# A change to a kernel

A Trainium2 kernel in raw Bass. Each change is traced through the code before it is run; then its result is given, and at the end why.

## The inputs

From the reference program:

~~~python
kernel_name = 'mk_macaron_d2_jaxref_r8_13ceb9'
~~~

The reference program's inputs, by name, type and shape:

~~~text
L0_attn_x: float32 [8, 256, 128]
L0_attn_w_qkv: float32 [384, 128]
L0_attn_b_qkv: float32 [384]
L0_attn_w_lepe: float32 [128, 1, 3]
L0_attn_b_lepe: float32 [128]
L0_ffn_router_w: float32 [64, 128]
L0_ffn_w_gate: float32 [64, 128, 96]
L0_ffn_w_up: float32 [64, 128, 96]
L0_ffn_w_down: float32 [64, 96, 128]
L0_ffn_ws_gate_up: float32 [128, 192]
L0_ffn_ws_down: float32 [96, 128]
L1_attn_Wq: float32 [128, 1024]
L1_attn_bq: float32 [1024]
L1_attn_Wk: float32 [128, 1024]
L1_attn_Wv: float32 [128, 1024]
L1_attn_Wproj: float32 [1024, 128]
L1_attn_bproj: float32 [128]
L1_attn_Wr: float32 [128, 160]
L1_attn_br: float32 [160]
L1_attn_b_nd: float32 [10, 128]
L1_ffn_Wg: float32 [128, 8]
L1_ffn_bg: float32 [8]
L1_ffn_W1: float32 [8, 128, 512]
L1_ffn_b1: float32 [8, 512]
L1_ffn_W2: float32 [8, 512, 128]
L1_ffn_b2: float32 [8, 128]
~~~

## The kernel

This version passes the check below. Parts that the changes do not touch are left out, as marked.

~~~python
from contextlib import ExitStack
import numpy as np
import concourse.bass as bass
from concourse import mybir
F32 = mybir.dt.float32
BF16 = mybir.dt.bfloat16
I32 = mybir.dt.int32
F32R = mybir.dt.float32r
ALU = mybir.AluOpType
ACT = mybir.ActivationFunctionType
AX = mybir.AxisListType
ds = bass.ds
P = 128
BATCH = 8
SEQ = 256
TOKENS = BATCH * SEQ
TILES = TOKENS // P
BLOCK = 512
EPS = 1e-5
E0, TOP0, F0, CAPACITY = 64, 8, 96, 64
# ... lines 21 to 23 left out
    def __init__(self, sem, start=0):
        self.sem, self.n = sem, start
    def on(self, ins):
        self.n += 1
        ins.then_inc(self.sem, 1)
        return self.n
class Core:
# ... lines 31 to 40 stand in the diff
    nc, ctx = core.nc, core.ctx
    core.x = ctx.enter_context(nc.sbuf_tensor("x", [P, TILES, P], F32))
    core.ident = ctx.enter_context(nc.sbuf_tensor("ident", [P, P], F32))
    core.identb = ctx.enter_context(nc.sbuf_tensor("identb", [P, P], BF16))
    core.tri = ctx.enter_context(nc.sbuf_tensor("tri", [P, P], BF16))
    core.ones = ctx.enter_context(nc.sbuf_tensor("ones", [P, P], BF16))
    core.psum = ctx.enter_context(nc.psum_tensor("psum", [P, 8, 512], F32))
    core.bank = [core.psum[:, i, :] for i in range(8)]
    core.const_filled = core.sem("const_filled")
    core.const_ready = core.sem("const_ready")
    def pool(eng):
        eng.memset(core.ident[:, :], 0.0).then_inc(core.const_filled, 1)
        eng.memset(core.identb[:, :], 0.0).then_inc(core.const_filled, 1)
        eng.memset(core.tri[:, :], 1.0).then_inc(core.const_filled, 1)
        eng.memset(core.ones[:, :], 1.0).then_inc(core.const_ready, 1)
        eng.wait_ge(core.const_filled, 3)
        for m in (core.ident, core.identb):
            eng.affine_select(out=m[:, :], in_=m[:, :], compare_op=ALU.not_equal, fill=1.0,
                              base=0, pattern=[[-1, P]], channel_multiplier=1).then_inc(core.const_ready, 1)
        eng.affine_select(out=core.tri[:, :], in_=core.tri[:, :], compare_op=ALU.is_ge, fill=0.0,
                          base=0, pattern=[[1, P]], channel_multiplier=-1).then_inc(core.const_ready, 1)
    return pool
class LayerNorm:
    def __init__(self, core, ctx, name):
        nc = core.nc
        self.core = core
        sb = lambda n, s, d=F32: ctx.enter_context(nc.sbuf_tensor(f"{name}_{n}", s, d))
        self.xn = sb("xn", [P, TILES, P])
        self.xnT = sb("xnT", [P, TOKENS])
# ... lines 70 to 79 left out
        self.xn_ready = core.sem(f"{name}_xn_ready")
        self.turned = core.sem(f"{name}_turned")
        self.xnT_ready = core.sem(f"{name}_xnT_ready")
    def vector(self, dve):
        c = Chain(self.chain)
        def step(ins):
            dve.wait_ge(c.sem, c.on(ins))
# ... lines 87 to 94 left out
        dve.tensor_scalar(ve, self.mean_var[:, :, 1], EPS, None, ALU.add).then_inc(self.var_ready, 1)
# ... lines 96 to 101 left out
        for t in range(TILES):
            dve.tensor_scalar(self.xn[:, t, :], x[:, t, :], self.mean_var[:, t, 0:1], self.rstd[:, t:t + 1],
                              ALU.subtract, ALU.mult).then_inc(self.xn_ready, 1)
    def tensor(self, pe):
        for t in range(TILES):
            pe.wait_ge(self.xn_ready, t + 1)
# ... lines 108 to 111 left out
    def scalar(self, act):
        act.wait_ge(self.var_ready, 1)
        act.activation(self.std[:, :], self.ve[:, :], ACT.Sqrt).then_inc(self.std_ready, 1)
        for q in range(4):
            act.wait_ge(self.turned, q + 1)
            act.activation(self.xnT[:, 512 * q:512 * q + 512], self.ps[q][:, :], ACT.Copy).then_inc(self.xnT_ready, 1)
# ... lines 118 to 126 left out
def mixture_one(core, name, ctx, w):
    nc = core.nc
    sb = lambda n, s, d=F32: ctx.enter_context(nc.sbuf_tensor(f"{name}_{n}", s, d))
    ln = LayerNorm(core, ctx, name)
    bank = core.bank
    NB = TOKENS // BLOCK
    SLOTS = 2
# ... lines 134 to 152 left out
    weight = sb("weight", [P, TILES, E1])
    wrest = sb("wrest", [P, TILES, E1])
    wpart = sb("wpart", [P, TILES, W3], BF16)
# ... lines 156 to 167 left out
    sem = lambda n: core.sem(f"{name}_{n}")
    loaded = sem("loaded")
# ... lines 170 to 196 left out
    def sync(sp):
        sp.dma_start(wg[:, :], w["Wg"]).then_inc(loaded, 16)
        sp.dma_start(bg[:, :], w["bg"].unsqueeze(0).to_broadcast([P, E1])).then_inc(loaded, 16)
        sp.dma_start(b1[:, :, :], w["b1"]).then_inc(loaded, 16)
        for i in range(3):
            sp.dma_start(b2[E1 * i:E1 * i + E1, :], w["b2"]).then_inc(loaded, 16)
# ... lines 203 to 208 left out
    def gpsimd(pool):
# ... lines 210 to 214 left out
        pool.affine_select(out=lower[:, :, :], in_=lower[:, :, :], compare_op=ALU.is_gt, fill=0.0,
                           base=0, pattern=[[1, E1], [-1, E1]], channel_multiplier=0).then_inc(consts, 1)
        for i in range(3):
            pool.wait_ge(filled, 2 + i)
            pool.affine_select(out=select[:, :, :], in_=select[:, :, :], compare_op=ALU.not_equal, fill=1.0,
                               base=-E1 * i, pattern=[[-1, E1], [0, P]], channel_multiplier=1).then_inc(filled, 1)
        for e in range(E1):
            pool.wait_ge(w_high, e + 1)
            for full, high, low in ((w1, w1h, w1l), (w2, w2h, w2l)):
                rest_part(pool, low[:, e, :], full[:, e % RAW, :], high[:, e, :]).then_inc(w_rest, 1)
        def rest(b, e):
# ... lines 226 to 236 left out
    def tensor(pe):
        ln.tensor(pe)
        pe.wait_ge(loaded, 6 * 16)
        for q in range(4):
            pe.wait_ge(ln.xnT_ready, q + 1)
# ... lines 242 to 253 left out
        def spread(b, e):
            pe.wait_ge(h_weighted, b * (E1 * FC1) + (e * FC1 + FC1))
            pe.matmul(ps_w[e % 2], select[:, e, :], wT[:, ds(b * BLOCK, BLOCK)], start=True, stop=True).then_inc(w_spread, 1)
# ... lines 257 to 270 left out
        def turn(b):
            pe.wait_ge(y_copied, b + 2)
            pe.wait_ge(y_added, b + 1)
            for t in range(4):
                last = pe.transpose(ps_t[:, P * t:P * t + P], yT[:, P * t:P * t + P], core.ident[:, :])
            last.then_inc(y_turned, 1)
        pe.sem_inc(relu_done, 4)
        pe.sem_inc(down_done, SLOTS)
        pe.sem_inc(h_weighted, 2 * FC1)
        pe.sem_inc(y_copied, 1)
        pe.sem_inc(y_turned, 1)
        pe.sem_inc(y_added, 1)
# ... lines 283 to 309 left out
    def scalar(act):
        def copy(out, in_):
            return act.activation(out, in_, ACT.Copy)
        def high_parts(experts):
            for e in experts:
                act.wait_ge(w_loaded[e], 32)
                high_part(copy, w1h[:, e, :], w1[:, e % RAW, :])
                high_part(copy, w2h[:, e, :], w2[:, e % RAW, :]).then_inc(w_high, 1)
        ln.scalar(act)
        act.wait_ge(ln.xnT_ready, 4)
        high_part(copy, xh[:, :], ln.xnT[:, :]).then_inc(x_cut, 1)
# ... lines 321 to 329 left out
        def copy_out(b):
            act.wait_ge(down_done, b * E1 + (E1 + SLOTS))
            act.wait_ge(y_turned, b + 1)
            act.activation(yT[:, :], ps_y, ACT.Copy).then_inc(y_copied, 1)
# ... lines 334 to 337 left out
        for q in range(4):
            act.wait_ge(wT_turned, q + 1)
            act.activation(wT[0:W3, BLOCK * q:BLOCK * q + BLOCK], bank[4 + q].bitcast(BF16)[0:W3, 0:BLOCK],
                           ACT.Copy).then_inc(wT_ready, 1)
# ... lines 342 to 348 left out
    def vector(dve):
        ln.vector(dve)
        c_ = Chain(chain)
        def step(ins):
            dve.wait_ge(c_.sem, c_.on(ins))
# ... lines 354 to 359 left out
        dve.tensor_tensor(logit[:, :, :], logit[:, :, :], bcast(total, E1), ALU.subtract).then_inc(shifted, 1)
        dve.wait_ge(x_cut, 1)
        rest_part(dve, xl[:, :], ln.xnT[:, :], xh[:, :]).then_inc(x_cut, 1)
# ... lines 363 to 381 left out
        dve.wait_ge(loaded, 6 * 16)
        for value, rest, parts in (
                (weight[:, :, :], wrest[:, :, :], [wpart[:, :, E1 * i:E1 * i + E1] for i in range(3)]),
                (b2[:, :], b2rest[:, :], [b2part[0:W3, i, :] for i in range(3)])):
# ... lines 386 to 389 left out
        dve.sem_inc(weights_ready, 1)
        def weigh_and_cut(b, e):
            at = b * (E1 * FC1)
            dve.wait_ge(w_spread, b * E1 + (e + 1))
            def weigh(c):
                dve.wait_ge(relu_done, at + (e * FC1 + c + 5))
                hc = h[:, e % SLOTS, c, :]
                dve.tensor_tensor(hc, hc, ps_w[e % 2], ALU.mult).then_inc(h_weighted, 1)
            def cut(c):
                dve.wait_ge(h_weighted, at + (e * FC1 + c + 1 + 2 * FC1))
                high_part(dve.tensor_copy, hh[:, e % SLOTS, c, :], h[:, e % SLOTS, c, :]).then_inc(h_high, 1)
            weigh(0)
            for c in range(FC1):
                if c + 1 < FC1:
                    weigh(c + 1)
                cut(c)
            dve.wait_ge(h_high, at + (e * FC1 + FC1))
            c = FC1 - 1
            rest_part(dve, hl[:, e % SLOTS, c, :], h[:, e % SLOTS, c, :], hh[:, e % SLOTS, c, :]).then_inc(rest_dve, 1)
        def add(b):
            dve.wait_ge(y_turned, b + 2)
            xb = core.x[:, ds(b * 4, 4), :]
            dve.tensor_tensor(xb, xb, ps_t.rearrange("p (t n) -> p t n", n=P), ALU.add).then_inc(y_added, 1)
        for e in range(LAG):
            weigh_and_cut(0, e)
        def block(b, first, last):
            for e in range(E1):
                if not last or e + LAG < E1:
                    weigh_and_cut(*following(b, e))
                if e == 0 and not first:
                    add(b - 1)
        block(0, True, False)
        with dve.Fori(0, NB - 2) as i:
            block(i + 1, False, False)
        block(NB - 1, False, True)
        add(NB - 1)
    return dict(sync=sync, gpsimd=gpsimd, tensor=tensor, scalar=scalar, vector=vector)
def mixture_zero(core, name, ctx, w):
    nc = core.nc
    sb = lambda n, s, d=F32: ctx.enter_context(nc.sbuf_tensor(f"{name}_{n}", s, d))
    ln = LayerNorm(core, ctx, name)
    bank = core.bank
    PAIRS = E0 // 2
    WP = 4
    WE = 4
    WSLOTS = 10
    QUADS = E0 // WE
    CE = BLOCK // CAPACITY
# ... lines 438 to 447 stand in the diff
    repl = sb("repl", [P, TILES, E0])
    mask = sb("mask", [P, TILES, E0], BF16)
    weight = sb("weight", [P, TILES, E0])
    base = sb("base", [P, TILES, E0])
    place = sb("place", [P, TILES + 1, E0], BF16)
# ... lines 453 to 469 stand in the diff
    hidden = sb("hidden", [P, 2, 2, F0])
    hiddenT = sb("hiddenT", [F0, 2, 2 * P])
    YRING = 2
    ys = sb("ys", [P, YRING * WP, P])
# ... lines 474 to 481 stand in the diff
    exp_done = sem("exp_done")
    mask_ready = sem("mask_ready")
    counted = sem("counted")
    chain = sem("chain")
    count_ready = sem("count_ready")
    weights_ready = sem("weights_ready")
    rounded = sem("rounded")
    cut = sem("cut")
    sh_gu = sem("sh_gu")
    sh_silu = sem("sh_silu")
    sh_h = sem("sh_h")
    sh_y = sem("sh_y")
    sh_added = sem("sh_added")
    s_made = [sem(f"s_made{i}") for i in range(2)]
# ... lines 496 to 502 stand in the diff
    h_ready = sem("h_ready")
    h_turned = sem("h_turned")
    hT_ready = sem("hT_ready")
    y_done = sem("y_done")
# ... lines 507 to 520 stand in the diff
        return bank[5 + q % 2][0:F0, 0:2 * P]
    def ys_group(g):
        return ys[:, WP * (g % YRING):WP * (g % YRING) + WP, :]
    def y_bank(g):
        return bank[2 + g % 2]
    def sync(sp):
        sp.dma_start(wr[:, :], w["router"]).then_inc(loaded, 16)
        sp.dma_start(wsgu[:, :], w["ws_gate_up"]).then_inc(loaded, 16)
        sp.dma_start(wsd[:, :], w["ws_down"]).then_inc(loaded, 16)
# ... lines 530 to 535 stand in the diff
            sp.dma_start(wd[s][:, :, :], w["down"][:, WE * q:WE * q + WE, :]).then_inc(w_loaded[s], 16)
# ... lines 537 to 546 stand in the diff
            rest_part(pool, ypart[:, p, 1, :], ys_group(g), ypart[:, p, 0, :]).then_inc(y_cut, 1)
    def tensor(pe):
        ln.tensor(pe)
        pe.wait_ge(loaded, 64)
        for q in range(4):
            pe.wait_ge(ln.xnT_ready, q + 1)
            for i in range(4 * q, 4 * q + 4):
                last = pe.matmul(bank[4 + i // 8][:, E0 * (i % 8):E0 * (i % 8) + E0], ln.xnT[:, P * i:P * i + P],
                                 wr[:, :], start=True, stop=True)
        last.then_inc(logits_done, 1)
        def shared(q):
            gate, up = bank[2 * (q % 2)], bank[2 * (q % 2) + 1]
            xq = ln.xnT[:, BLOCK * q:BLOCK * q + BLOCK]
# ... lines 560 to 576 left out
            m = mask[:, 8 * h:8 * h + 8, :].rearrange("p t e -> p (t e)")
            pe.matmul(bank[4 + h], core.tri[:, :], m, start=True, stop=True)
            last = pe.matmul(bank[6 + h], core.ones[:, :], m, start=True, stop=True)
        last.then_inc(counted, 1)
        shared_out(2)
        shared(3)
# ... lines 583 to 618 stand in the diff
            for j in range(2):
                for i in range(2):
                    at = P * (2 * q + j) + CAPACITY * i
                    last = pe.matmul(gate_up_bank(q)[CAPACITY * i:CAPACITY * i + CAPACITY, j, :],
                                     XT[:, at:at + CAPACITY], wgu[s][:, 2 * j + i, :], start=True, stop=True)
            last.then_inc(gu_done, 1)
        def turn_hidden(q):
# ... lines 626 to 628 left out
            for j in range(2):
                last = pe.transpose(turned_bank(q)[:, P * j:P * j + P], hidden[:, q % 2, j, :], core.ident[:, :])
            last.then_inc(h_turned, 1)
        def down(q):
            g = q // 2
            pe.wait_ge(hT_ready, q + 1)
            if q % 2 == 0 and g >= 2:
                pe.wait_ge(ys_ready, g - 1)
            for j in range(2):
                for i in range(2):
                    at = P * (2 * (q % 2) + j)
                    last = pe.matmul(y_bank(g)[CAPACITY * i:CAPACITY * i + CAPACITY, at:at + P],
# ... lines 641 to 718 stand in the diff
            act.activation(gate[:, q % 2, :, :], gate_up_bank(q)[:, :, 0:F0], ACT.Silu).then_inc(silu_done, 1)
            if q >= 4 and q % 2 == 0:
# ... lines 721 to 731 stand in the diff
        def step(ins):
            dve.wait_ge(c.sem, c.on(ins))
        def shared_hidden(q):
            dve.wait_ge(sh_silu, q + 1)
            if q >= 2:
                dve.wait_ge(sh_y, q - 1)
            dve.tensor_tensor(hT[:, q % 2, :], act_s[:, q % 2, :], bank[2 * (q % 2) + 1][0:F0, :],
                              ALU.mult).then_inc(sh_h, 1)
        def shared_add(q):
            dve.wait_ge(sh_y, q + 1)
# ... lines 742 to 747 stand in the diff
            lg = bank[4 + h].rearrange("p (t e) -> p t e", e=E0)
            step(dve.tensor_reduce(most[:, 8 * h:8 * h + 8], lg, AX.X, ALU.max))
            step(dve.tensor_tensor(ex[:, 8 * h:8 * h + 8, :], lg, bcast(most[:, 8 * h:8 * h + 8], E0), ALU.subtract))
        dve.sem_inc(shifted, 1)
        dve.wait_ge(exp_done, 1)
        for i in range(TILES):
# ... lines 754 to 760 left out
        dve.sem_inc(mask_ready, 1)
        shared_hidden(1)
        shared_add(0)
        step(dve.scalar_tensor_tensor(weight[:, :, :], repl[:, :, :], 0.0, ex[:, :, :], ALU.is_lt, ALU.mult))
        step(dve.tensor_reduce(den, top[:, :, :], AX.X, ALU.add))
        step(dve.reciprocal(den, den))
        step(dve.tensor_scalar(den, den, 0.5, None, ALU.mult))
        step(dve.tensor_tensor(weight[:, :, :], weight[:, :, :], bcast(den, E0), ALU.mult))
        dve.sem_inc(weights_ready, 1)
        shared_hidden(2)
        shared_add(1)
        dve.wait_ge(counted, 1)
        step(dve.memset(base[:, 0, :], 0.0))
        for i in range(TILES - 1):
            tot = bank[6 + i // 8][:, E0 * (i % 8):E0 * (i % 8) + E0]
# ... lines 776 to 782 stand in the diff
        for h in range(2):
            cum = bank[4 + h].rearrange("p (t e) -> p t e", e=E0)
            bh = base[:, 8 * h:8 * h + 8, :]
            step(dve.tensor_tensor(bh, bh, cum, ALU.add))
        step(dve.scalar_tensor_tensor(base[:, :, :], base[:, :, :], float(CAPACITY), base[:, :, :], ALU.is_le, ALU.mult))
        step(dve.tensor_tensor(place[:, 0:TILES, :], base[:, :, :], mask[:, :, :], ALU.mult))
        dve.sem_inc(count_ready, 1)
        shared_add(3)
# ... lines 791 to 815 stand in the diff
                dve.wait_ge(h_turned, q - 1)
            dve.tensor_tensor(hidden[:, q % 2, :, :], gate[:, q % 2, :, :], gate_up_bank(q)[:, :, F0:2 * F0],
                              ALU.mult).then_inc(h_ready, 1)
        def take_turned(q):
            dve.wait_ge(h_turned, q + 1)
# ... lines 821 to 823 left out
        def take_outputs(g):
            dve.wait_ge(y_done, 2 * g + 2)
            p = slice(WP * g, WP * g + WP)
            if g >= YRING:
                dve.wait_ge(y_cut, g - YRING + 1)
            dve.tensor_tensor(ys_group(g), y_bank(g).rearrange("p (q n) -> p q n", n=P), bcast(wslot[:, p], P),
                              ALU.mult).then_inc(ys_ready, 1)
        for q in range(QUADS + 1):
            if q < QUADS:
                take_hidden(q)
            if q >= 1:
                take_turned(q - 1)
# ... lines 836 to 856 stand in the diff
VW = 32
def attention_zero(core, name, ctx, w):
    nc = core.nc
    sb = lambda n, s, d=F32: ctx.enter_context(nc.sbuf_tensor(f"{name}_{n}", s, d))
    ln = LayerNorm(core, ctx, name)
    bank = core.bank
    SCALE = float(1.0 / np.sqrt(D0))
# ... lines 864 to 874 left out
    rest = sb("rest", [P, 2, 4, P])
    part = [sb(f"part{i}", [P, 2, TILES, P], BF16) for i in range(3)]
    V = sb("V", [P, TILES, P])
    vT = sb("vT", [P, BLOCK])
    lT = sb("lT", [P, TOKENS])
# ... lines 880 to 891 left out
    loaded = core.sem(f"{name}_loaded")
# ... lines 893 to 901 left out
    rounded = core.sem(f"{name}_rounded")
# ... lines 903 to 907 left out
    st_ready = core.sem(f"{name}_st_ready")
# ... lines 909 to 926 left out
    def sync(sp):
        sp.dma_start(wqkv[:, :, :], w["w_qkv"]).then_inc(loaded, 16)
        sp.dma_start(bqkv[:, :, :], w["b_qkv"].unsqueeze(0).to_broadcast([P, 3, P])).then_inc(loaded, 16)
        sp.dma_start(bv[:, :], w["b_v"]).then_inc(loaded, 16)
        sp.dma_start(wl[:, :], w["w_lepe"]).then_inc(loaded, 16)
        sp.dma_start(bl[:, :], w["b_lepe"]).then_inc(loaded, 16)
        sp.dma_start(cos[:, :, :], w["rope_cos"]).then_inc(loaded, 16)
        sp.dma_start(sin[:, :, :], w["rope_sin"]).then_inc(loaded, 16)
    def gpsimd(pool):
# ... lines 936 to 944 left out
        pool.affine_select(out=select[:, :, :], in_=select[:, :, :], compare_op=ALU.not_equal, fill=1.0, base=0,
                           pattern=[[-1, H0], [0, P]], channel_multiplier=1).then_inc(filled, 1)
        pool.wait_ge(filled, 8)
        pool.affine_select(out=select[:, :, :], in_=select[:, :, :], compare_op=ALU.not_equal, fill=1.0, base=-H0,
                           pattern=[[-1, H0], [0, P]], channel_multiplier=1).then_inc(consts, 1)
        pool.wait_ge(consts, 4)
        pool.wait_ge(loaded, 7 * 16)
        for q in range(4):
            for i, out in enumerate((rest[:, :, :, :], part[2][:, :, 4 * q:4 * q + 4, :])):
                pool.wait_ge(rounded, 2 * q + (i + 1))
                rounds = part[i][:, :, 4 * q:4 * q + 4, :]
                before = (z, rest)[i]
# ... lines 957 to 987 left out
    def tensor(pe):
        def turn_stack(b, s, v, ahead=1):
# ... lines 990 to 993 left out
            if v >= ahead or ahead == 1:
                pe.wait_ge(st_ready, b * UNITS + (v + 2 - ahead))
# ... lines 996 to 1000 left out
        def scores_by_query(b, s, m):
            h, qt = 2 * (m // 2), m % 2
            if h % HG == 0 and qt == 0:
                pe.wait_ge(st_ready, b * UNITS + (2 * (h // HG) + 3))
# ... lines 1005 to 1076 left out
        pe.wait_ge(loaded, 7 * 16)
        for q in range(4):
            pe.wait_ge(ln.xnT_ready, q + 1)
            if q:
                pe.wait_ge(qkv_read, q)
            for i in range(3):
                for t in range(4):
                    at = P * (4 * q + t)
# ... lines 1085 to 1091 left out
            if q == 3:
                pe.wait_ge(ln.xnT_ready, 4)
                pe.sem_inc(st_ready, 1)
# ... lines 1095 to 1098 left out
        pe.sem_inc(max_done, 1)
        pe.sem_inc(p_ready, 2)
        pe.sem_inc(pv_done, 2)
        pe.sem_inc(o_ready, 1)
        pe.sem_inc(o_added, 1)
        pe.sem_inc(l_added, 1)
        pe.sem_inc(shift_ready, 1)
        pe.wait_ge(st_ready, UNITS + 1)
# ... lines 1107 to 1116 left out
    def scalar(act):
        def copy(out, in_):
            return act.activation(out, in_, ACT.Copy)
        def take_turned(b, s, v, ahead=1):
# ... lines 1121 to 1123 left out
            copy(turned[s][a][:, HG * g:HG * g + HG, :],
                 out.rearrange("p (h n) -> p h n", n=SEQ)).then_inc(st_ready, 1)
# ... lines 1126 to 1136 left out
        for q in range(4):
# ... lines 1138 to 1143 left out
            act.activation(part[0][:, :, 4 * q:4 * q + 4, :], z[:, :, :, :], ACT.Copy).then_inc(rounded, 1)
            act.wait_ge(rest_ready, 2 * q + 1)
            act.activation(part[1][:, :, 4 * q:4 * q + 4, :], rest[:, :, :, :], ACT.Copy).then_inc(rounded, 1)
# ... lines 1147 to 1158 left out
    def vector(dve):
        ln.vector(dve)
        c = Chain(chain)
        def step(ins):
            dve.wait_ge(c.sem, c.on(ins))
        dve.wait_ge(loaded, 7 * 16)
        for q in range(4):
# ... lines 1166 to 1174 left out
            dve.sem_inc(qkv_read, 1)
# ... lines 1176 to 1185 left out
            dve.sem_inc(vT_ready, 1)
# ... lines 1187 to 1202 left out
            dve.sem_inc(rot_ready, 1)
# ... lines 1204 to 1210 left out
        def split_maxima(b, s):
# ... lines 1212 to 1215 left out
            dve.tensor_tensor(mparts[:, :, H0:2 * H0], negmax[:, :, :], mparts[:, :, 0:H0],
                              ALU.subtract).then_inc(parts_ready, 1)
# ... lines 1218 to 1220 left out
        def add_convolution(b):
            dve.wait_ge(l_turned, b + 1)
            xb = core.x[:, ds(b * 2, 2), :]
            dve.tensor_tensor(xb, xb, bank[7][:, 0:SEQ].rearrange("p (t n) -> p t n", n=P), ALU.add).then_inc(l_added, 1)
# ... lines 1225 to 1227 left out
        def finish_group(b, s, g):
# ... lines 1229 to 1232 left out
            dve.tensor_tensor(attn[:, :, :, :], o[:, :, :, 0:D0], bcast(rden[:, :, :], D0), ALU.mult).then_inc(o_scaled, 1)
# ... lines 1234 to 1236 left out
            xg = core.x[:, ds(b * 2, 2), HG * D0 * g:HG * D0 * g + HG * D0]
            dve.tensor_tensor(xg, xg, attn[:, :, :, :].rearrange("p t j d -> p t (j d)"), ALU.add).then_inc(o_added, 1)
# ... lines 1239 to 1272 left out
def attention_one(core, name, ctx, w):
    nc = core.nc
    sb = lambda n, s, d=F32: ctx.enter_context(nc.sbuf_tensor(f"{name}_{n}", s, d))
    ln = LayerNorm(core, ctx, name)
    bank = core.bank
# ... lines 1278 to 1299 left out
    SLOTS = 4
# ... lines 1301 to 1305 left out
    sums = sb("sums", [P, SLOTS, 2])
# ... lines 1307 to 1316 left out
    loaded = core.sem(f"{name}_loaded")
# ... lines 1318 to 1346 left out
    def at(b, kind):
# ... lines 1348 to 1393 left out
    def gpsimd(pool):
# ... lines 1395 to 1401 left out
        def split(b):
            if b >= 2:
                pool.wait_ge(piece_done, (b - 1) * PIECES)
            full, high, rest = ln.xnT[:, SEQ * b:SEQ * b + SEQ], xs[0][:, b % 2, :], xs[1][:, b % 2, :]
# ... lines 1406 to 1422 left out
    def tensor(pe):
# ... lines 1424 to 1426 left out
        def piece(b, kind):
# ... lines 1428 to 1451 left out
            else:
                t, half = j // 2, j % 2
# ... lines 1454 to 1479 left out
        def turn(b, c):
            for i in range(2):
                n = b * H1 + 2 * c + i
                pe.wait_ge(pn_ready, n + 1)
                if n >= 2:
                    pe.wait_ge(pT_ready, n - 1)
                for j in range(3):
                    last = pe.transpose(bank[2 + i][:, P * j:P * j + P], pr[:, n % SLOTS, P * j:P * j + P],
                                        core.ident[:, :])
                last.then_inc(p_turned, 1)
        def values(b, c):
# ... lines 1491 to 1500 left out
            for kt, keys, queries in ((0, slice(0, SEQ), slice(0, SEQ)), (1, slice(SEQ, 3 * P), slice(P, SEQ))):
                for i in range(2):
                    h = 2 * c + i
                    last = pe.matmul(o[D1 * i:D1 * i + D1, queries], V[s][:, kt, D1 * h:D1 * h + D1],
                                     PT[:, (2 * m + i) % TSLOTS, keys], start=(kt == 0), stop=(kt == 1),
                                     skip_group_check=True)
# ... lines 1507 to 1534 left out
    def store_piece(eng, is_act, b, kind):
# ... lines 1536 to 1539 left out
        copy = (lambda dst, src: eng.activation(dst, src, ACT.Copy)) if is_act else eng.tensor_copy
# ... lines 1541 to 1545 left out
        elif which == "G":
            q, c, half = j // 4, (j % 4) // 2, j % 2
# ... lines 1548 to 1557 left out
        else:
            t, half = j // 2, j % 2
# ... lines 1560 to 1569 left out
        for raw, parts in cuts:
# ... lines 1571 to 1606 left out
    def vector(dve):
# ... lines 1608 to 1610 left out
        for i, (raw, parts) in enumerate(cuts):
# ... lines 1612 to 1617 left out
        def logits(b, h):
# ... lines 1619 to 1625 left out
            S = bank[h % 2]
# ... lines 1627 to 1638 left out
        def add(b):
# ... lines 1640 to 1658 left out
        core = Core(nc, ctx)
# ... lines 1660 to 1718 left out
    step = np.exp(np.arange(0, D0, 2, dtype=np.float32) * np.float32(-np.log(10000.0) / D0))
# ... lines 1720 to 1748 left out
    for name, value in laid.items():
# ... lines 1750 to 1755 left out
~~~

## The check

Each version is built for the chip and then run in the instruction-level simulator with its race detector on. The run must end, and the outputs must be finite and agree with the reference within bounds. A version can fail by a data race, a semaphore race, a deadlock, NaN or inf, wrong values, a read of memory that it has not written, or a refusal by the build. The simulator fills memory that was never written with NaN and refuses most reads of bytes that still belong to an earlier tile.

## Change 1, to the kernel above

~~~diff
--- before.py
+++ after.py
@@ -31,10 +31,15 @@
     def __init__(self, nc, ctx):
         self.nc, self.ctx = nc, ctx
         self.stage_sems = []
+        self.indirect_sems = [ctx.enter_context(nc.semaphore(f"indirect{i}")) for i in range(8)]
     def sem(self, name):
         s = self.ctx.enter_context(self.nc.semaphore(name))
         self.stage_sems.append(s)
         return s
+    def indirect(self, n):
+        own = self.indirect_sems[:n]
+        self.stage_sems.extend(own)
+        return own
 def bcast(ap, n):
     return ap.unsqueeze(len(ap.shape)).to_broadcast(list(ap.shape) + [n])
 def constants(core):
@@ -438,10 +443,12 @@
     CHUNKS = E0 // CE
     HALF = CHUNKS // 2
     RING = 4
+    GROUP = 4
     wr = sb("wr", [P, E0])
     wsgu = sb("wsgu", [P, 2 * F0])
     wsd = sb("wsd", [F0, P])
     number = sb("number", [P, CAPACITY])
+    numbers = sb("numbers", [P, CAPACITY, CE], BF16)
     wgu = [sb(f"wgu{i}", [P, WE, 2 * F0]) for i in range(WSLOTS)]
     wd = [sb(f"wd{i}", [F0, WE, P]) for i in range(WSLOTS)]
     ex = sb("ex", [P, TILES, E0])
@@ -453,17 +460,21 @@
     top = sb("top", [P, TILES, TOP0])
     col = sb("col", [P, 2, TILES])
     room = sb("room", [1, 2, TILES])
-    count_f = sb("count_f", [1, 1])
-    count = sb("count", [1, 1], I32)
+    count_f = sb("count_f", [1, 2])
+    count = sb("count", [1, 2], I32)
+    tokens = sb("tokens", [P, GROUP * P])
+    token_f = sb("token_f", [P, PAIRS])
     zeros = sb("zeros", [P, BLOCK], BF16)
-    xpart = sb("xpart", [P, 3, TILES, P], BF16)
-    xrest = sb("xrest", [P, TILES, P])
-    wpart = sb("wpart", [P, TILES, E0, 3], BF16)
+    COLS = 5
+    wpart = sb("wpart", [P, TILES, E0, COLS], BF16)
     wrest = sb("wrest", [P, TILES, E0])
     S = sb("S", [P, RING, BLOCK], BF16)
+    wnow = sb("wnow", [P, RING, CE, COLS], BF16)
+    token = sb("token", [P, PAIRS], I32)
+    xg = sb("xg", [P, PAIRS - TILES, P])
     XT = sb("XT", [P, E0 * CAPACITY])
-    wboth = sb("wboth", [P, PAIRS, 2])
     wslot = sb("wslot", [P, PAIRS])
+    tile_of = sb("tile_of", [P, HALF * WP])
     act_s = sb("act_s", [F0, 2, BLOCK])
     hT = sb("hT", [F0, 2, BLOCK])
     gate = sb("gate", [P, 2, 2, F0])
@@ -474,8 +485,14 @@
     ypart = sb("ypart", [P, PAIRS, 2, P])
     ST = sb("ST", [P, RING, BLOCK])
     summed = sb("summed", [P, P])
+    xn_dram = nc.dram_tensor(f"{name}_xn_dram", [TOKENS, P], F32)
     sem = lambda n: core.sem(f"{name}_{n}")
     loaded = sem("loaded")
+    xn_stored = sem("xn_stored")
+    numbered = sem("numbered")
+    tokens_ready = sem("tokens_ready")
+    xg_loaded = core.indirect(CHUNKS)
+    xg_turned = sem("xg_turned")
     filled = sem("filled")
     logits_done = sem("logits_done")
     shifted = sem("shifted")
@@ -496,7 +513,6 @@
     s_used = [sem(f"s_used{i}") for i in range(2)]
     gathered = sem("gathered")
     xt_ready = sem("xt_ready")
-    wslot_ready = sem("wslot_ready")
     w_loaded = [sem(f"w_loaded{i}") for i in range(WSLOTS)]
     gu_done = sem("gu_done")
     silu_done = sem("silu_done")
@@ -507,14 +523,23 @@
     ys_ready = sem("ys_ready")
     y_rounded = sem("y_rounded")
     y_cut = sem("y_cut")
-    c_made = sem("c_made")
-    c_turned = sem("c_turned")
-    st_ready = sem("st_ready")
+    st_made = sem("st_made")
+    st_used = sem("st_used")
+    shifted_on = sem("shifted_on")
     combined = sem("combined")
     sum_read = sem("sum_read")
     x_added = sem("x_added")
-    three_parts = ((ln.xn[:, :, :], xrest[:, :, :], [xpart[:, i, :, :] for i in range(3)]),
-                   (weight[:, :, :], wrest[:, :, :], [wpart[:, :, :, i] for i in range(3)]))
+    wparts = [wpart[:, :, :, i] for i in range(3)]
+    def expert_slots(slot, i):
+        return S[:, slot, :].rearrange("p (n e) -> p e n", e=CE)[:, i, :]
+    def gathered_rows(p):
+        return ln.xn[:, p, :] if p < TILES else xg[:, p - TILES, :]
+    def token_bank(half):
+        return bank[4 + half]
+    def sum_bank(t):
+        return bank[t // 2][:, 2 * P * (t % 2):2 * P * (t % 2) + 2 * P]
+    def xg_bank(k):
+        return bank[(7, 4)[k % 2]]
     def gate_up_bank(q):
         return bank[q % 2][:, 0:4 * F0].rearrange("p (j n) -> p j n", n=2 * F0)
     def turned_bank(q):
@@ -530,6 +555,9 @@
         sp.dma_start(number[:, :], w["slot_number"].unsqueeze(0).to_broadcast([P, CAPACITY])).then_inc(loaded, 16)
         for q in range(QUADS):
             s = q % WSLOTS
+            if q == WSLOTS:
+                sp.wait_ge(ln.xn_ready, TILES)
+                sp.dma_start(xn_dram[:, :].rearrange("(t p) d -> p t d", p=P), ln.xn[:, :, :]).then_inc(xn_stored, 16)
             if q >= WSLOTS:
                 sp.wait_ge(y_done, q - WSLOTS + 1)
             sp.dma_start(wgu[s][:, :, :], w["gate_up"][:, WE * q:WE * q + WE, :]).then_inc(w_loaded[s], 16)
@@ -537,10 +565,21 @@
     def gpsimd(pool):
         pool.memset(zeros[:, :], 0.0).then_inc(filled, 1)
         pool.memset(place[:, TILES, :], 0.0).then_inc(filled, 1)
-        for i, (value, rest, parts) in enumerate(three_parts):
-            for k, (full, out) in enumerate(((value, rest), (rest, parts[2]))):
-                pool.wait_ge(rounded, 2 * i + (k + 1))
-                pool.tensor_tensor(out, full, parts[k], ALU.subtract).then_inc(cut, 1)
+        pool.iota(tokens[:, :], [[1, GROUP * P]], base=0, channel_multiplier=0,
+                  allow_small_or_imprecise_dtypes=True).then_inc(numbered, 1)
+        pool.iota(wpart[:, :, :, 3], [[0, TILES], [0, E0]], base=0, channel_multiplier=1,
+                  allow_small_or_imprecise_dtypes=True).then_inc(numbered, 1)
+        pool.iota(wpart[:, :, :, 4], [[1, TILES], [0, E0]], base=0, channel_multiplier=0,
+                  allow_small_or_imprecise_dtypes=True).then_inc(numbered, 1)
+        for k, (full, out) in enumerate(((weight[:, :, :], wrest[:, :, :]), (wrest[:, :, :], wparts[2]))):
+            pool.wait_ge(rounded, k + 1)
+            pool.tensor_tensor(out, full, wparts[k], ALU.subtract).then_inc(cut, 1)
+        pool.wait_ge(xn_stored, 16)
+        for p in range(PAIRS):
+            pool.wait_ge(tokens_ready, p // (HALF * WP) + 1)
+            pool.indirect_dma_start(gathered_rows(p), None, xn_dram[:, :],
+                                    bass.IndirectOffsetOnAxis(ap=token[:, p:p + 1], axis=0), bounds_check=TOKENS - 1,
+                                    oob_is_err=False).then_inc(xg_loaded[p // WP], 16)
         for g in range(PAIRS // WP):
             pool.wait_ge(y_rounded, g + 1)
             p = slice(WP * g, WP * g + WP)
@@ -583,36 +622,37 @@
         shared_out(3)
         pe.wait_ge(sh_added, 4)
         pe.wait_ge(filled, 2)
+        pe.wait_ge(numbered, 3)
         pe.wait_ge(cut, 2)
         pe.wait_ge(count_ready, 1)
         n = pe.value_load(count[0:1, 0:1], min_val=1, max_val=TILES)
         lhs0 = zeros[:, 0:P]
-        pe.matmul(bank[4], lhs0, zeros[:, :], start=True, stop=False, skip_group_check=True)
-        pe.wait_ge(cut, 4)
         for half in range(2):
-            for k in range(HALF):
-                if half:
-                    pe.wait_ge(xt_ready, k + 1)
-                pe.matmul(bank[k], lhs0, zeros[:, :], start=True, stop=False, skip_group_check=True)
+            pe.matmul(token_bank(half), lhs0, zeros[:, :], start=True, stop=False, skip_group_check=True)
             pe.sem_inc(s_used[half], RING)
             with pe.Fori(0, n) as t:
                 for k in range(HALF):
                     pe.wait_ge(s_made[half], t * HALF + (k + 1))
-                    for i in range(3):
-                        pe.matmul(bank[k], xpart[:, i, ds(t, 1), :].rearrange("p t n -> p (t n)"), S[:, k, :],
-                                  start=False, stop=False, skip_group_check=True)
                     for j in range(WP):
-                        p = (half * HALF + k) * WP + j
-                        rhs = wpart[:, ds(t, 1), 2 * p:2 * p + 2, :].rearrange("p t e i -> p (t e i)")
-                        last = pe.matmul(bank[4][:, 6 * p:6 * p + 6], S[:, k, P * j:P * j + P], rhs,
-                                         start=False, stop=False, skip_group_check=True)
+                        for i in range(2):
+                            at = COLS * (k * WP + j)
+                            last = pe.matmul(token_bank(half)[CAPACITY * i:CAPACITY * i + CAPACITY, at:at + COLS],
+                                             expert_slots(k, 2 * j + i), wnow[:, k, 2 * j + i, :], start=False, stop=False,
+                                             skip_group_check=True)
                     last.then_inc(s_used[half], 1)
-            for k in range(HALF):
-                pe.matmul(bank[k], lhs0, zeros[:, :], start=False, stop=True, skip_group_check=True).then_inc(gathered, 1)
-        pe.matmul(bank[4], lhs0, zeros[:, :], start=False, stop=True, skip_group_check=True).then_inc(gathered, 1)
-        pe.wait_ge(xt_ready, 2 * HALF)
+            pe.matmul(token_bank(half), lhs0, zeros[:, :], start=False, stop=True, skip_group_check=True).then_inc(gathered, 1)
+        pe.wait_ge(tokens_ready, 2)
+        def turn_tokens(k):
+            pe.wait_ge(xg_loaded[k], 16 * WP)
+            if k >= 2:
+                pe.wait_ge(xt_ready, k - 1)
+            for j in range(WP):
+                last = pe.transpose(xg_bank(k)[:, P * j:P * j + P], gathered_rows(WP * k + j), core.ident[:, :])
+            last.then_inc(xg_turned, 1)
         def gate_up(q):
             s = q % WSLOTS
+            if q % 2 == 0:
+                pe.wait_ge(xt_ready, q // 2 + 1)
             pe.wait_ge(w_loaded[s], 32 * (q // WSLOTS + 1))
             if q >= 2:
                 pe.wait_ge(h_ready, q - 1)
@@ -641,78 +681,64 @@
                                      hiddenT[:, q % 2, P * j + CAPACITY * i:P * j + CAPACITY * i + CAPACITY],
                                      wd[q % WSLOTS][:, 2 * j + i, :], start=True, stop=True)
             last.then_inc(y_done, 1)
+        turn_tokens(0)
         for q in range(QUADS + 2):
+            if q % 2 == 0 and q // 2 + 1 < CHUNKS:
+                turn_tokens(q // 2 + 1)
             if q < QUADS:
                 gate_up(q)
             if 1 <= q < QUADS + 1:
                 turn_hidden(q - 1)
             if q >= 2:
                 down(q - 2)
-        pe.wait_ge(wslot_ready, 1)
         pe.wait_ge(ys_ready, PAIRS // WP)
-        pe.sem_inc(combined, RING)
+        groups = pe.value_load(count[0:1, 1:2], min_val=1, max_val=TILES // GROUP)
+        pe.sem_inc(st_used, RING)
         pe.sem_inc(sum_read, 1)
-        pe.sem_inc(c_turned, RING)
-        pe.sem_inc(st_ready, RING)
-        with pe.Fori(0, n) as t:
-            def turn(k):
-                pe.wait_ge(c_made, t * CHUNKS + (k + 1))
-                pe.wait_ge(st_ready, t * CHUNKS + (k + 1))
-                for j in range(WP):
-                    last = pe.transpose(bank[k % RING].bitcast(BF16)[:, P * j:P * j + P],
-                                        S[:, k % RING, P * j:P * j + P], core.identb[:, :])
-                last.then_inc(c_turned, 1)
-            def combine(k):
-                pe.wait_ge(st_ready, t * CHUNKS + (k + RING + 1))
-                pe.wait_ge(y_cut, k + 1)
-                if k == 0:
-                    pe.wait_ge(sum_read, t + 1)
-                for j in range(WP):
-                    p = k * WP + j
-                    last = pe.matmul(bank[6][:, 0:2 * P], ST[:, k % RING, P * j:P * j + P].bitcast(F32R),
+        with pe.Fori(0, groups) as g:
+            for p in range(PAIRS):
+                pe.wait_ge(st_made, g * PAIRS + (p + 1))
+                if p % WP == 0:
+                    pe.wait_ge(y_cut, p // WP + 1)
+                if p == 0:
+                    pe.wait_ge(sum_read, g + 1)
+                for t in range(GROUP):
+                    last = pe.matmul(sum_bank(t), ST[:, p % RING, P * t:P * t + P].bitcast(F32R),
                                      ypart[:, p, :, :].rearrange("p i n -> p (i n)").bitcast(F32R),
-                                     start=(p == 0), stop=(p == PAIRS - 1))
-                last.then_inc(combined, 1)
-            turn(0)
-            turn(1)
-            for k in range(CHUNKS):
-                if k + 2 < CHUNKS:
-                    turn(k + 2)
-                combine(k)
+                                     start=(p == 0), stop=(p == PAIRS - 1), skip_group_check=True)
+                last.then_inc(st_used, 1)
+            pe.sem_inc(combined, 1)
     def scalar(act):
         def copy(out, in_):
             return act.activation(out, in_, ACT.Copy)
         ln.scalar(act)
-        act.wait_ge(ln.xn_ready, TILES)
-        copy(xpart[:, 0, :, :], ln.xn[:, :, :]).then_inc(rounded, 1)
         act.wait_ge(shifted, 1)
         act.activation(ex[:, :, :], ex[:, :, :], ACT.Exp).then_inc(exp_done, 1)
-        def round_part(i, k):
-            value, rest, parts = three_parts[i]
+        def round_part(k):
             if k == 1:
-                act.wait_ge(cut, 2 * i + 1)
-            copy(parts[k], (value, rest)[k]).then_inc(rounded, 1)
+                act.wait_ge(cut, 1)
+            copy(wparts[k], (weight, wrest)[k][:, :, :]).then_inc(rounded, 1)
         for q in range(4):
             act.wait_ge(sh_gu, q + 1)
             if q >= 2:
                 act.wait_ge(sh_h, q - 1)
             act.activation(act_s[:, q % 2, :], bank[2 * (q % 2)][0:F0, :], ACT.Silu).then_inc(sh_silu, 1)
             if q == 1:
-                round_part(0, 1)
                 act.wait_ge(weights_ready, 1)
-                round_part(1, 0)
+                round_part(0)
             if q == 2:
-                round_part(1, 1)
-        act.wait_ge(count_ready, 1)
-        n = act.value_load(count[0:1, 0:1], min_val=1, max_val=TILES)
-        for k in range(2 * HALF):
-            act.wait_ge(gathered, k + 1)
-            act.activation(XT[:, BLOCK * k:BLOCK * k + BLOCK], bank[k % HALF], ACT.Copy).then_inc(xt_ready, 1)
+                round_part(1)
+        def take_tokens(k):
+            act.wait_ge(xg_turned, k + 1)
+            act.activation(XT[:, BLOCK * k:BLOCK * k + BLOCK], xg_bank(k), ACT.Copy).then_inc(xt_ready, 1)
         def round_outputs(g):
             act.wait_ge(ys_ready, g + 1)
             p = slice(WP * g, WP * g + WP)
             high_part(copy, ypart[:, p, 0, :], ys_group(g)).then_inc(y_rounded, 1)
+        take_tokens(0)
         for q in range(QUADS):
+            if q % 2 == 0 and q // 2 + 1 < CHUNKS:
+                take_tokens(q // 2 + 1)
             act.wait_ge(gu_done, q + 1)
             if q >= 2:
                 act.wait_ge(h_ready, q - 1)
@@ -721,11 +747,6 @@
                 round_outputs(q // 2 - 2)
         round_outputs(PAIRS // WP - 2)
         round_outputs(PAIRS // WP - 1)
-        with act.Fori(0, n) as t:
-            for k in range(CHUNKS):
-                act.wait_ge(c_turned, t * CHUNKS + (k + RING + 1))
-                act.wait_ge(combined, t * CHUNKS + (k + 1))
-                copy(ST[:, k % RING, :].bitcast(F32R), bank[k % RING].bitcast(BF16)[:, 0:BLOCK]).then_inc(st_ready, 1)
     def vector(dve):
         ln.vector(dve)
         c = Chain(chain)
@@ -742,6 +763,8 @@
             xq = core.x[:, 4 * q:4 * q + 4, :]
             dve.scalar_tensor_tensor(xq, bank[2 * (q % 2)].rearrange("p (t n) -> p t n", n=P), 0.5, xq,
                                      ALU.mult, ALU.add).then_inc(sh_added, 1)
+        dve.wait_ge(loaded, 64)
+        step(dve.tensor_copy(numbers[:, :, :], bcast(number[:, :], CE)))
         most, den = (col[:, i, :] for i in range(2))
         dve.wait_ge(logits_done, 1)
         for h in range(2):
@@ -776,7 +799,9 @@
             step(dve.tensor_tensor(base[:, i + 1, :], base[:, i, :], tot, ALU.add))
         step(dve.tensor_reduce(room[:, 0, :], base[0:1, :, :], AX.X, ALU.min))
         step(dve.tensor_scalar(room[:, 1, :], room[:, 0, :], float(CAPACITY), None, ALU.is_lt))
-        step(dve.tensor_reduce(count_f[:, :], room[:, 1, :], AX.X, ALU.add))
+        dve.tensor_reduce(count_f[:, 0:1], room[:, 1, :], AX.X, ALU.add)
+        step(dve.tensor_reduce(count_f[:, 1:2], room[:, 1, :].rearrange("p (g t) -> p g t", t=GROUP)[:, :, 0], AX.X,
+                               ALU.add))
         step(dve.tensor_copy(count[:, :], count_f[:, :]))
         shared_add(2)
         shared_hidden(3)
@@ -791,25 +816,27 @@
         dve.wait_ge(sh_added, 4)
         n = dve.value_load(count[0:1, 0:1], min_val=1, max_val=TILES)
         def make_chunk(t, k, slot):
-            return dve.tensor_tensor(S[:, slot, :].rearrange("p (t e n) -> p t e n", t=1, n=CAPACITY),
-                                     bcast(place[:, ds(t, 1), CE * k:CE * k + CE], CAPACITY),
-                                     number[:, :].unsqueeze(1).unsqueeze(1).to_broadcast([P, 1, CE, CAPACITY]),
-                                     ALU.is_equal)
+            return dve.tensor_tensor(S[:, slot, :].rearrange("p (t n e) -> p t n e", t=1, e=CE),
+                                     place[:, ds(t, 1), CE * k:CE * k + CE].unsqueeze(2)
+                                     .to_broadcast([P, 1, CAPACITY, CE]),
+                                     numbers[:, :, :].unsqueeze(1), ALU.is_equal)
         for half in range(2):
-            if half:
-                dve.wait_ge(gathered, HALF)
+            dve.wait_ge(cut, 2)
+            dve.wait_ge(numbered, 3)
             with dve.Fori(0, n) as t:
                 for k in range(HALF):
                     dve.wait_ge(s_used[half], t * HALF + (k + 1))
+                    e = (half * HALF + k) * CE
+                    dve.tensor_copy(wnow[:, k, :, :].unsqueeze(1), wpart[:, ds(t, 1), e:e + CE, :])
                     make_chunk(t, half * HALF + k, k).then_inc(s_made[half], 1)
-        dve.wait_ge(gathered, 2 * HALF + 1)
-        step(dve.tensor_reduce(wboth[:, :, :], bank[4][:, 0:6 * PAIRS].rearrange("p (q e i) -> p q e i", e=2, i=3),
-                               AX.X, ALU.add))
-        for i in range(2):
-            own = slice(CAPACITY * i, CAPACITY * i + CAPACITY)
-            last = dve.tensor_copy(wslot[own, :], wboth[own, :, i])
-        step(last)
-        dve.sem_inc(wslot_ready, 1)
+            dve.wait_ge(gathered, half + 1)
+            pairs = slice(half * HALF * WP, (half + 1) * HALF * WP)
+            sums = token_bank(half)[:, 0:HALF * WP * COLS].rearrange("p (q i) -> p q i", i=COLS)
+            step(dve.tensor_copy(tile_of[:, :], sums[:, :, 4]))
+            dve.scalar_tensor_tensor(token[:, pairs], tile_of[:, :], float(P), sums[:, :, 3], ALU.mult, ALU.add)
+            dve.scalar_tensor_tensor(token_f[:, pairs], tile_of[:, :], float(P), sums[:, :, 3], ALU.mult, ALU.add)
+            dve.tensor_reduce(wslot[:, pairs], sums[:, :, 0:3], AX.X, ALU.add).then_inc(tokens_ready, 1)
+        dve.wait_ge(tokens_ready, 2)
         def take_hidden(q):
             dve.wait_ge(silu_done, q + 1)
             if q >= 2:
@@ -836,21 +863,23 @@
             if q >= 4 and q % 2 == 0:
                 take_outputs(q // 2 - 2)
         take_outputs(PAIRS // WP - 1)
-        dve.wait_ge(c_turned, RING)
-        for k in range(RING):
-            make_chunk(0, k, k).then_inc(c_made, 1)
-        with dve.Fori(0, n) as t:
-            for k in range(RING, CHUNKS + RING):
-                dve.wait_ge(c_turned, t * CHUNKS + (k + 1))
-                ahead = k // CHUNKS
-                make_chunk(t + ahead, k % CHUNKS, k % RING).then_inc(c_made, 1)
-            dve.wait_ge(combined, t * CHUNKS + (CHUNKS + RING))
-            dve.tensor_reduce(summed[:, :], bank[6][:, 0:2 * P].rearrange("p (i n) -> p n i", i=2), AX.X,
-                              ALU.add).then_inc(sum_read, 1)
-            dve.wait_ge(sum_read, t + 2)
-            xt = core.x[:, ds(t, 1), :].rearrange("p t n -> p (t n)")
-            dve.tensor_tensor(xt, xt, summed[:, :], ALU.add).then_inc(x_added, 1)
-            dve.wait_ge(x_added, t + 1)
+        groups = dve.value_load(count[0:1, 1:2], min_val=1, max_val=TILES // GROUP)
+        with dve.Fori(0, groups) as g:
+            for p in range(PAIRS):
+                dve.wait_ge(st_used, g * PAIRS + (p + 1))
+                dve.tensor_scalar(ST[:, p % RING, :].bitcast(F32R), tokens[:, :], token_f[:, p:p + 1], None,
+                                  ALU.is_equal).then_inc(st_made, 1)
+            dve.wait_ge(st_made, g * PAIRS + PAIRS)
+            dve.tensor_scalar(token_f[:, :], token_f[:, :], -float(GROUP * P), None, ALU.add).then_inc(shifted_on, 1)
+            dve.wait_ge(combined, g + 1)
+            xg4 = core.x[:, ds(g * GROUP, GROUP), :]
+            sums = core.psum[:, 0:2, :].rearrange("p b (t i n) -> p (b t) i n", t=2, i=2)
+            dve.tensor_tensor(xg4, xg4, sums[:, :, 0, :], ALU.add).then_inc(x_added, 1)
+            dve.wait_ge(x_added, g * 2 + 1)
+            dve.wait_ge(shifted_on, g + 1)
+            dve.tensor_tensor(xg4, xg4, sums[:, :, 1, :], ALU.add).then_inc(x_added, 1)
+            dve.sem_inc(sum_read, 1)
+            dve.wait_ge(x_added, g * 2 + 2)
     return dict(sync=sync, gpsimd=gpsimd, tensor=tensor, scalar=scalar, vector=vector)
 H0, D0 = 16, 8
 HG = 4
~~~

### Trace

1. The hunks in order.
- `Core.indirect`: eight shared semaphores, added to `stage_sems`.
- Buffers: new `numbers`, `tokens`, `token_f`, `token`, `wnow`, `xg`, `tile_of`; `wpart` gets 5 columns; `xpart`, `xrest`, `wboth` go.
- `xn_dram`, with semaphores `xn_stored`, `numbered`, `tokens_ready`, `xg_loaded`, `xg_turned`, `st_made`, `st_used`, `shifted_on`.
- sync: stores `ln.xn` to DRAM at `q == WSLOTS`.
- gpsimd: three iotas, one cut chain instead of two, 32 indirect gathers.
- tensor: slot matmuls into banks 4 and 5, transposes into banks 7 and 4, combine into banks 0 and 1.
- scalar: `take_tokens` added; the old gather evacuation and the ST copy go.
- vector: `numbers`, second count, `wnow`, token decode, one-hot ST, per-group add.

2. Sizes. `CE` = 512/64 = 8, `CHUNKS` = 8, `HALF` = 4, `PAIRS` = 32, `TILES` = 16, so `xg` holds 16 pairs. `make_chunk` has three operands of [P,1,64,8]: `S` laid out as (n e), `place` broadcast over n, and `numbers`. `expert_slots` then reads 64 columns at step 8. Output partitions are 0–63 or 64–127, with columns up to 5·15+5 = 80. Shapes and indices agree.

3. Could bf16 spoil a token number? Column 3 is 0..127 and column 4 is 0..15, both exact in bf16. The token is 128·tile + row, formed in fp32 and written to int32. An empty slot yields token 0 with weight 0, a harmless row. The values close.

4. Banks 4 and 5 while accumulating. One matmul of `zeros[:, :]` with `start=True` covers the whole bank, and every later matmul there has `start=False`. The Trainium skill (PSUM) says those later matmuls add where the bit is set. The last cumulative read of bank 4 or 5 precedes `count_ready`, which PE awaits. This accumulation is sound.

5. `S` and `wnow` reuse. `s_used[half]` starts at 4; the wait for t=0,k=0 is 1, and t=1,k=0 needs 5, the first real matmul increment. For half 1, DVE first passes `dve.wait_ge(gathered, half + 1)` with half=0, so all half-0 reads are complete. `wnow` is written before the chunk whose increment PE awaits, on one FIFO engine. Ordered.

6. Gather. Pool waits `xn_stored` 16, then `tokens_ready` 1 for p=0..15 and 2 for p=16..31. Overwriting `ln.xn` is safe because its DRAM store has completed and the LayerNorm transposes precede the logits. Four DMAs share each `xg_loaded`, and PE waits for 64, the full total. SP issues the store before its `y_done` wait at q=10, so no cycle arises there.

7. Expert pipeline. `turn_tokens(k)` alternates banks 7 and 4 and waits `xt_ready` k−1 from k=2, which is the copy of chunk k−2. PE awaits `tokens_ready` 2, so DVE has finished with banks 4 and 5. `gate_up(q)` waits q//2+1, matching two quads per chunk. Scalar issues chunk 1 before quad 0 and chunk 2 at q=2, in PE's order. At q=4 `round_outputs(0)` needs `ys_ready` 1, from DVE's `take_outputs(0)`, which waits for PE's `down(1)` in trip 3. No deadlock is visible.

8. ST ring. `st_used` starts at 4; p=4 waits 5, the matmuls of p=0. In group 1, p=0 waits 33, which is p=28's increment, the previous user of slot 0. The token shift waits for all 32 `st_made`, and the next group follows the `shifted_on` wait. Those counts close.

9. Does DVE's read of banks 0 and 1 follow the last matmuls? PE runs `last.then_inc(st_used, 1)` and then a separate `pe.sem_inc(combined, 1)`. DVE runs `dve.wait_ge(combined, g + 1)` and reads `core.psum[:, 0:2, :]`. The Trainium skill (PSUM) states that a sequencer-only semaphore operation waits only for earlier instructions to be dispatched, so its increment can fire while a matmul is in flight. DVE's highest `st_used` wait in group 0 is p=31's, value 32, which is 4 + 28: it proves p=0..27 complete. No wait on DVE covers p=28..31, each of which has four matmuls of 256 columns. The removed code attached `combined` to the matmul with `last.then_inc(combined, 1)`; that completion edge is gone. This is an unordered PE write against a DVE read of the same bank.

10. The reverse edge. `dve.tensor_tensor(xg4, xg4, sums[:, :, 1, :], ALU.add).then_inc(x_added, 1)` is followed by `dve.sem_inc(sum_read, 1)`, and only then by the wait on `x_added`. When a second group runs, PE may pass `sum_read` and start writing bank 0 while that read is unfinished. In the passing code the visible `sem_inc` after `step(...)` follows a completion wait, as with `weights_ready` and `count_ready`. Here the wait comes after the increment.

11. Are the accumulation groups independent? `sum_bank(0)` and `sum_bank(1)` are the two halves of bank 0; 2 and 3 share bank 1. At p=0, t=0 starts columns 0–255. Then t=1, also with `start=True`, clears the written bits of the whole bank. At p=1, t=0 has `start=False` over clear bits, so it overwrites instead of adding. The Trainium skill (PSUM) describes exactly this loss for two open groups in one bank and quadrant. Pair 0 (experts 0 and 1) is lost for the first and third tile of every group. This is a second fault, of wrong finite values.

12. Remaining vector places. The two `count_f` reductions precede one `step`, on a FIFO engine. `room` is reduced at tiles 0, 4, 8, 12, giving a group count of at least 1. The two adds into `xg4` are separated by the `x_added` wait 2g+1. Nothing further is found.

13. Ranking. The missing completion edge on `combined` is met in the first combine group, whatever the data, and the race detector would meet it at that read. The lost pair shows only when outputs are compared. `sum_read` needs a second group. The forecast is a data race on PSUM banks 0 and 1; should the increment turn out to be ordered behind the matmuls, wrong values remain.

Verdict before the run: it fails with a data race (chance of passing: 7 in 100).

### Result

The version failed with a data race.

~~~text
PsumBankConflict: PSUM bank conflict (core 0): DVE READ(psum) and the earlier PE WRITE(psum) both use PSUM bank 0, partitions 0-31, and nothing orders them: the earlier instruction is PE instruction #766 and engine DVE is only synchronized with PE instructions through #752.
Prior Instruction I-2284 :  PE Matmult out=[dt.float32@psum_set+256:[[4096, 128], [1, 256]]] in=[dt.float32r@f0_ypart_set+7936:[[8192, 128], [1, 256]], dt.float32r@f0_ST_set+1664:[[2048, 128], [1, 128]]] start_tensor_calc=False stop_tensor_calc=True tile_size=(128, 128) tile_position=(0, 0) 
Current Instruction I-12156 : DVE TensorTensor out=[dt.float32@x_set:R[DVE_tmp_12163][[2048, 128], [1, 512]]] in=[dt.float32@x_set:R[DVE_tmp_12163][[2048, 128], [1, 512]], dt.float32@psum_set:[[4096, 128], [256, 4], [1, 128]]] op=AluOpType.add  update:S[f0_x_added]++1
~~~

## Trying a fix

Steps 9, 10 and 11 found these faults. PE #766 is p=31, t=1, writing `psum+256`; #752 is p=27, t=3. Completion needs `st_used` at 36 + 32g; `sum_read` must follow `x_added`, and each shared bank needs one opening start.

~~~diff
--- before.py
+++ after.py
@@ -527,5 +527,4 @@
     st_used = sem("st_used")
     shifted_on = sem("shifted_on")
-    combined = sem("combined")
     sum_read = sem("sum_read")
     x_added = sem("x_added")
@@ -703,10 +702,11 @@
                 if p == 0:
                     pe.wait_ge(sum_read, g + 1)
+                    for b in range(2):
+                        pe.matmul(bank[b], lhs0, zeros[:, :], start=True, stop=False, skip_group_check=True)
                 for t in range(GROUP):
                     last = pe.matmul(sum_bank(t), ST[:, p % RING, P * t:P * t + P].bitcast(F32R),
                                      ypart[:, p, :, :].rearrange("p i n -> p (i n)").bitcast(F32R),
-                                     start=(p == 0), stop=(p == PAIRS - 1), skip_group_check=True)
+                                     start=False, stop=(p == PAIRS - 1), skip_group_check=True)
                 last.then_inc(st_used, 1)
-            pe.sem_inc(combined, 1)
     def scalar(act):
         def copy(out, in_):
@@ -872,5 +872,5 @@
             dve.wait_ge(st_made, g * PAIRS + PAIRS)
             dve.tensor_scalar(token_f[:, :], token_f[:, :], -float(GROUP * P), None, ALU.add).then_inc(shifted_on, 1)
-            dve.wait_ge(combined, g + 1)
+            dve.wait_ge(st_used, g * PAIRS + (PAIRS + RING))
             xg4 = core.x[:, ds(g * GROUP, GROUP), :]
             sums = core.psum[:, 0:2, :].rearrange("p b (t i n) -> p (b t) i n", t=2, i=2)
@@ -879,6 +879,6 @@
             dve.wait_ge(shifted_on, g + 1)
             dve.tensor_tensor(xg4, xg4, sums[:, :, 1, :], ALU.add).then_inc(x_added, 1)
+            dve.wait_ge(x_added, g * 2 + 2)
             dve.sem_inc(sum_read, 1)
-            dve.wait_ge(x_added, g * 2 + 2)
     return dict(sync=sync, gpsimd=gpsimd, tensor=tensor, scalar=scalar, vector=vector)
 H0, D0 = 16, 8
~~~

The new wait counts the increment carried by p=31's last matmul, so both banks are complete before DVE reads them. `sum_read` now follows both finished reads. One zero matmul opens each whole bank and the later ones add, so pair 0 survives. PE needs DVE's next `st_made` before the next group, and DVE's wait needs only the current group, so no cycle arises. The remaining risk is an untested second group or a later stage that the first fault hid. Chance of passing: 82 in 100.

The patched version failed with a semaphore race.

~~~text
SemaphoreRace: Pool (I-1074) drains, which waits for semaphore $100 indirect0 to reach 128, the software DGE's count for the DMAs it queued on it, but the semaphore is at 64 after being decremented or cleared without a dma_reset: on hardware Pool is still waiting (dma_reset the semaphore before clearing it).
~~~

### A second try, on top of the first

The run reports no bank conflict; a fault that the first one hid now shows. Each use of `mixture_zero` queues WP = 4 gathers of 16 on each semaphore from `core.indirect`, so 64. `Core` makes `indirect0` once, and Pool's queue count of 128 is two uses. The semaphore holds 64, one use: `self.stage_sems.extend(own)` put it in the list that left-out code likely clears between stages, while the software DGE keeps its own total. The repair must keep the two totals equal. No printed line shows how a `dma_reset` is issued, so the eight semaphores stay out of the list and are never cleared there. PE's wait then needs the earlier uses' 64 added, or a second use would pass before its gathers land.

~~~diff
--- before.py
+++ after.py
@@ -33,12 +33,13 @@
         self.stage_sems = []
         self.indirect_sems = [ctx.enter_context(nc.semaphore(f"indirect{i}")) for i in range(8)]
+        self.indirect_total = 0
     def sem(self, name):
         s = self.ctx.enter_context(self.nc.semaphore(name))
         self.stage_sems.append(s)
         return s
-    def indirect(self, n):
-        own = self.indirect_sems[:n]
-        self.stage_sems.extend(own)
-        return own
+    def indirect(self, n, count):
+        before = self.indirect_total
+        self.indirect_total += count
+        return self.indirect_sems[:n], before
 def bcast(ap, n):
     return ap.unsqueeze(len(ap.shape)).to_broadcast(list(ap.shape) + [n])
@@ -492,5 +493,5 @@
     numbered = sem("numbered")
     tokens_ready = sem("tokens_ready")
-    xg_loaded = core.indirect(CHUNKS)
+    xg_loaded, xg_before = core.indirect(CHUNKS, 16 * WP)
     xg_turned = sem("xg_turned")
     filled = sem("filled")
@@ -643,5 +644,5 @@
         pe.wait_ge(tokens_ready, 2)
         def turn_tokens(k):
-            pe.wait_ge(xg_loaded[k], 16 * WP)
+            pe.wait_ge(xg_loaded[k], xg_before + 16 * WP)
             if k >= 2:
                 pe.wait_ge(xt_ready, k - 1)
~~~

With no clear between uses, each semaphore reaches 64 and then 128, as the software DGE counts. PE waits for 64 in the first use and 128 in the second, both full totals. The base is kept while the program is built, so it holds if each use is a separate call, as the `name` argument suggests. A run-time loop around one call, or a demand for zero semaphores at the end, would break it; the values of later stages are also untested. Chance of passing: 77 in 100.

The patched version passed the check.

The run confirms the patched version in the simulator only; it was not run on a chip. The patch cures the faults and keeps the change. It adds order once: "`sum_read` must follow `x_added`" is false, since PE's wait for the next group's first `st_made` already orders that read. The second try guessed at left-out lines for the clearing between stages. No run tested the zero matmuls or the `sum_read` swap alone.

## Why change 1 failed

The deciding rule is from the Trainium skill's PSUM page: a semaphore operation that the sequencer executes waits only for the dispatch of earlier instructions, so it is no completion signal. Before the change, `last.then_inc(combined, 1)` sat on the matmul itself and protected the read of the sums.

DVE's last `st_used` wait in group 0 is for 32 = 4 + 28, which proves only p=0..27. The new wait is for 36 there, reached when p=31's last matmul completes.

The second fault has its own rule, which the check's message gives: a semaphore that software DGE DMAs increment, and that later ones increment again, must not be decremented or cleared in between without a `dma_reset`. Pool's drain waits for the count of all the DMAs queued on it, and a clear lowers only the semaphore. On hardware Pool would still be waiting.

A chip could also be harmed by the first fault: the PSUM page says a TensorE write meeting a VectorE read in one bank and quadrant raises `PSUM_COLLISION`, and colliding reads mostly get wrong data.

The trace in hindsight. Step 9 decided the first result, naming the pair of engines, the banks and the unproved p=28..31. Step 10 is false: in group 1 PE first runs `pe.wait_ge(st_made, g * PAIRS + (p + 1))`, which needs 33, and DVE issues that increment only after `dve.wait_ge(x_added, g * 2 + 2)` of group 0. The second add's read is then complete before PE writes bank 0 again, even though `sum_read` rises early. Step 13's remark that `sum_read` needs a second group falls with it.

Step 11's lost pair was never run alone, since the first race stopped that version and the first try mended both. Recounting step 11 gives tiles t=0 and t=2, as stated. The patched version opens both banks with zero matmuls and uses `start=False` afterwards.

Step 6 counts 64 rightly for one use, but did not follow the shared semaphores into a second use. Step 1 had noted that `Core.indirect` adds them to `stage_sems`, which is where the second fault entered. Steps 5 and 12 lean on in-order completion on DVE.

To carry over. When a completion increment is moved from the last matmul to a separate `sem_inc`, count which matmuls the reader's other waits still prove complete. Where two accumulation groups are open at once in one PSUM bank and quadrant, check that only the first matmul issued there has the start flag. Where software DGE DMAs of a later use increment the same semaphore again, either put a `dma_reset` before a clear of it between the uses, or leave it uncleared and carry its total into the later waits.
